# A change to a kernel

A Trainium2 kernel in raw Bass. Each change is traced through the code before it is run; then its result is given, and at the end why.

## The inputs

From the reference program:

~~~python
kernel_name = 'mk_lm_tower_d1_tok_ids512_r4_1aec15'
~~~

The reference program's inputs, by name, type and shape:

~~~text
x: int32 [8, 256]
fside_BSS_pre_trace: float32 [8, 256, 256]
fside_BSS_post_trace: float32 [8, 256, 256]
fside_BSS_attention: float32 [8, 256, 256]
L0_tok_latent_pre_weight: float32 [1, 256, 256]
L0_tok_latent_post_weight: float32 [1, 256, 256]
L0_tok_latent_pre_tau_s: float32 [1, 256, 256]
L0_tok_latent_post_tau_s: float32 [1, 256, 256]
L0_tok_v_w: float32 [128, 256]
L0_tok_v_b: float32 [128]
L0_attn_W_qkvb: float32 [1544, 128]
L0_attn_W_o: float32 [128, 512]
L0_attn_ln_g: float32 [128]
L0_attn_ln_b: float32 [128]
L0_ffn_and_w1: float32 [160, 160]
L0_ffn_and_b1: float32 [160]
L0_ffn_and_w2: float32 [160, 160]
L0_ffn_and_b2: float32 [160]
L0_ffn_or_w1: float32 [160, 160]
L0_ffn_or_b1: float32 [160]
L0_ffn_or_w2: float32 [160, 160]
L0_ffn_or_b2: float32 [160]
L0_ffn_xor_w1: float32 [160, 160]
L0_ffn_xor_b1: float32 [160]
L0_ffn_xor_w2: float32 [160, 160]
L0_ffn_xor_b2: float32 [160]
~~~

## The kernel

This version passes the check below. Parts that the changes do not touch are left out, as marked.

~~~python
from contextlib import ExitStack
import numpy as np
import concourse.bass as bass
from concourse import mybir
F32 = mybir.dt.float32
I32 = mybir.dt.int32
ALU = mybir.AluOpType
ACT = mybir.ActivationFunctionType
AX_X = mybir.AxisListType.X
P = 128
STEPS = 8
NEUR = 256
E = 128
HEADS, DH = 8, 64
NT = STEPS * NEUR // P
NPT = P // STEPS
HALVES = NEUR // P
SB = 2
CH = STEPS // SB
FEAT = 2 * 2 * DH
XW = 2 * DH + 2
QW = 4
NQ = P // 32
COMP = 2 * HEADS * STEPS + 3 * HEADS
OFF_SUM, OFF_BETA = 2 * HEADS * STEPS, 2 * HEADS * STEPS + 2 * HEADS
GE = 160
HID = 3 * GE
GIN = 8
DT = 0.001
EPS = 1e-5
ROUND = 12582912.0
C_ID, C_M16, C_M4, C_CAUS, C_RAMP, C_IOTA, C_STRI = 0, 128, 144, 148, 212, 276, 292
C_ALL = 356
PAIRS = NT // 2
ROWS_AHEAD = 4
GROUPS = NT // 4
TWO_PAIRS = 31
def av(t, off, *dims, parts=P, p0=0):
    a = t[:]
    step = a.ap[0][0]
    return bass.AP(a.tensor, a.offset + p0 * step + off, [[step, parts]] + [list(d) for d in dims])
def build(nc, spk_rows, spk_cols, pre, post, att, wpre, wpost, tpre, tpost, vwT, vb, wqkvT, woT, lng, lnb,
          w1, w2, b2, consts, out):
    ctx = ExitStack()
    with ctx:
        def sb(name, shape, dt=F32):
            return ctx.enter_context(nc.sbuf_tensor(name, shape, dt))
        def sem(name):
            return ctx.enter_context(nc.semaphore(name))
        cst = sb("cst", [P, C_ALL])
        X = sb("X", [P, 2, 2 * HEADS * XW])
        spk_i = X[:, 0, 0:STEPS * NEUR].bitcast(I32)
        vst = sb("vst", [P, NT * HEADS * DH])
        attT = vst[:, 0:2 * NEUR * STEPS]
        spk_f = vst[:, 2 * NEUR * STEPS:3 * NEUR * STEPS]
        spk_m = vst[:, 3 * NEUR * STEPS:4 * NEUR * STEPS]
        col_i = sb("col_i", [P, HALVES * STEPS], I32)
        col_f = sb("col_f", [P, HALVES * STEPS])
        col_m = sb("col_m", [P, HALVES * STEPS])
        lat = sb("lat", [P, 4, HALVES * NEUR])
        F = sb("F", [P, 2, 2 * HEADS * FEAT])
        FT = sb("FT", [P, HEADS, 2, 2, P])
# ... lines 63 to 85 left out
        xs = sb("xs", [P, 2, P])
        comp = sb("comp", [P, 2, COMP])
        gmask = sb("gmask", [P, 2 * HEADS * 32])
        cc = sb("cc", [P, STEPS * COMP])
        rsum = sb("rsum", [P, STEPS, 2 * HEADS])
        beta = sb("beta", [P, STEPS, HEADS])
        bk = sb("bk", [P, STEPS, HEADS])
        gn = sb("gn", [P, STEPS * HEADS * STEPS])
        an = sb("an", [P, STEPS * HEADS * STEPS])
        inv = sb("inv", [P, STEPS * HEADS * STEPS])
        prod = sb("prod", [P, 2, HEADS * STEPS * STEPS])
        nn = sb("nn", [P, STEPS * HEADS * STEPS])
        den = sb("den", [P, STEPS * HEADS])
        wc = sb("wc", [P, STEPS * HEADS * STEPS])
        wt = sb("wt", [P, 2, 2, HEADS * STEPS])
        wexp = X[:].rearrange("p u w -> p (u w)")[:, 0:4 * HEADS * P].rearrange("p (w u h t) -> p w u h t", w=2, u=2,
                                                                               h=HEADS)
        F_flat = F[:].rearrange("p u w -> p (u w)")
        vs = F_flat[:, 0:2048].rearrange("p (w u n) -> p w u n", w=2, u=2)
        oT = F_flat[:, 2048:4096].rearrange("p (w u c t) -> p w u c t", w=2, u=2, c=4)
        junk = F_flat[:, 4096:4096 + 12 * GE].rearrange("p (n e) -> p n e", e=GE)
        z_all = FT_flat[:, 0:NT * E]
        h2_all = FT_flat[:, NT * E:2 * NT * E]
        xa = sb("xa", [P, 2 * E])
        xn = sb("xn", [P, 2 * E])
        bits = sb("bits", [P, 2 * 64])
        top = sb("top", [P, 8])
        rem = sb("rem", [P, 8])
        U = sb("U", [P, 2, 2, GIN])
        UT = sb("UT", [GIN, 2, 2, P])
        w1s = sb("w1s", [GIN, 2, HID])
        w2s = sb("w2s", [P, HID])
        b2s = sb("b2s", [P, 3])
        opm = sb("opm", [P, 4, 3])
        nop = sb("nop", [P, 4, 3])
        anyop = sb("anyop", [P, 4])
        act2 = sb("act2", [P, 4])
        y = sb("y", [P, 4, 2, 3])
        res = sb("res", [P, 8])
        hot = sb("hot", [P, 8 * 16])
        comp_d = nc.dram_tensor("comp_scratch", (NT * P, COMP), F32, kind="Internal").ap()
        w_d = nc.dram_tensor("w_scratch", (NT * P, HEADS * STEPS), F32, kind="Internal").ap()
        pqk = ctx.enter_context(nc.psum_tensor("pqk", [P, 1024], F32))
        pv = ctx.enter_context(nc.psum_tensor("pv", [P, 512], F32))
        ptr = ctx.enter_context(nc.psum_tensor("ptr", [P, 2, 512], F32))
        pgr = ctx.enter_context(nc.psum_tensor("pgr", [P, 2, 512], F32))
        pms = ctx.enter_context(nc.psum_tensor("pms", [P, 512], F32))
        ident = cst[:, C_ID:C_ID + P]
        pback = [pms, pv]
        phid = [pqk[:], pgr[:].rearrange("p u n -> p (u n)")]
        s_cst, s_tau, s_wgt, s_spk, s_w = (sem(n) for n in (
            "consts_in", "taus_in", "latent_weights_in", "spikes_in", "weights_in"))
        s_trace = [sem(f"trace_in{k}") for k in range(CH)]
        s_exp = sem("latent_exp_done")
        s_lat = sem("latents_ready")
        s_dve = sem("vector_step")
        s_prod, s_pre, s_dpost = sem("pool_products"), sem("pre_trace_ready"), sem("post_trace_decayed")
        s_anew, s_atr, s_aev = sem("attention_new"), sem("attention_transposed"), sem("attention_evacuated")
        s_hmm, s_hev, s_htr, s_htok = sem("h_product"), sem("h_evacuated"), sem("h_transposed"), sem("h_in_tokens")
        s_var, s_rstd, s_hb = sem("variance_ready"), sem("rstd_ready"), sem("h_plus_bias_ready")
        s_x, s_xtr, s_xT = sem("x_ready"), sem("x_transposed"), sem("xT_ready")
        s_xs, s_qk, s_v = sem("x_staged"), sem("qk_product"), sem("v_product")
        s_bev = sem("beta_evacuated")
        s_relu, s_vev = sem("relu_done"), sem("v_evacuated")
        s_f, s_ftr, s_fev = sem("features_ready"), sem("features_transposed"), sem("features_evacuated")
        s_gram, s_comp = sem("gram_ready"), sem("blocks_ready")
        s_cout = [sem("blocks_stored0"), sem("blocks_stored1")]
        s_cused = sem("blocks_read")
        s_cin, s_wc, s_wout = sem("blocks_loaded"), sem("mix_weights_solved"), sem("mix_weights_stored")
        s_bload = [sem("back_tiles_loaded0"), sem("back_tiles_loaded1")]
        s_wexp = sem("mix_weights_expanded")
        s_oT, s_oTs, s_y, s_xa = sem("out_product"), sem("out_evacuated"), sem("wo_product"), sem("residual_added")
        s_bvar, s_brstd = sem("back_variance"), sem("back_rstd")
        s_u, s_ut, s_uts = sem("mlp_in_ready"), sem("mlp_in_transposed"), sem("mlp_in_evacuated")
        s_hid, s_mlp = sem("hidden_ready"), sem("hidden_used")
        s_res, s_out = sem("result_ready"), sem("result_stored")
        s_settled = sem("wait_carried")
        block = ctx.enter_context(nc.Block())
        def settled(eng):
            eng.sem_inc(s_settled, 1)
        @block.sync
        def _(sp):
            for credit_of, n in ((s_anew, 4), (s_atr, 2), (s_aev, 2), (s_v, 2),
                                 (s_relu, 1), (s_vev, 1), (s_f, 32), (s_ftr, 16), (s_fev, 2), (s_comp, 2),
                                 (s_cout[0], 16), (s_cout[1], 16),
                                 (s_oT, 3), (s_y, 3), (s_oTs, 2), (s_wexp, 3), (s_xa, 2), (s_hid, 3), (s_ut, 2),
                                 (s_uts, 2), (s_mlp, 2)):
                sp.sem_inc(credit_of, n)
            sp.dma_start(lat[:, 2, :], tpre.rearrange("(f p) j -> p f j", p=P)).then_inc(s_tau, 16)
            sp.dma_start(lat[:, 3, :], tpost.rearrange("(f p) j -> p f j", p=P)).then_inc(s_tau, 16)
            sp.dma_start(lat[:, 0, :], wpre.rearrange("(f p) j -> p f j", p=P)).then_inc(s_wgt, 16)
            sp.dma_start(lat[:, 1, :], wpost.rearrange("(f p) j -> p f j", p=P)).then_inc(s_wgt, 16)
            with sp.Fori(0, HALVES) as hf:
                for k in range(CH):
                    sp.wait_ge(s_anew, hf * CH + k + 1)
                    settled(sp)
                    for n, src in enumerate((pre, post, att)):
                        sp.dma_start(trace[k][n].rearrange("p (b j) -> p b j", b=SB),
                                     src[SB * k:SB * k + SB, bass.ds(hf * P, P), :].rearrange("b p j -> p b j")
                                     ).then_inc(s_trace[k], 16)
            def store_blocks(t, u):
                sp.wait_ge(s_comp, t + (1 + 2))
                settled(sp)
                sp.wait_ge(s_vev, t + (1 + 1))
                settled(sp)
                sp.dma_start(comp_d[bass.ds(t * P, P), :], comp[:, u, :]).then_inc(s_cout[u], 16)
            def by_neuron(dram, hf):
                return dram[hf * (NT * P // 2):(hf + 1) * (NT * P // 2), :].rearrange("(p s) c -> p (s c)", s=STEPS)
            for hf in range(HALVES):
                with sp.Fori(0, NT // 4) as m:
                    for u in range(2):
                        store_blocks(m * 2 + (hf * (NT // 2) + u), u)
                for u in range(2):
                    sp.wait_ge(s_cout[u], hf * 64 + (64 + 16))
                if hf:
                    sp.wait_ge(s_cused, hf)
                sp.dma_start(cc[:], by_neuron(comp_d, hf)).then_inc(s_cin, 16)
            def store_mix_weights(hf):
                sp.wait_ge(s_wc, hf + 1)
                sp.dma_start(by_neuron(w_d, hf), wc[:]).then_inc(s_wout, 16)
                sp.wait_ge(s_wout, 16 * (hf + 1))
            def load(p, w):
                sp.wait_ge(s_wexp, p * 2 + 1)
                settled(sp)
                sp.wait_ge(s_oT, p * 2 + 1)
                settled(sp)
                for u in range(2):
                    sp.dma_start(wt[:, w, u, :], w_d[bass.ds((p * 2 + u) * P, P), :]).then_inc(s_bload[w], 16)
                    sp.dma_start(vs[:, w, u, :], av(vst, (p * 2 + u) * 512, [1, 512])).then_inc(s_bload[w], 16)
            def store(b):
                sp.wait_ge(s_res, b + 1)
                for t in range(4 * b, 4 * b + 4):
                    sp.dma_start(out[:, t * NPT:(t + 1) * NPT, :].rearrange("t i e -> i t e"),
                                 z_all[:, t * E:(t + 1) * E]).then_inc(s_out, 16)
            sp.wait_ge(s_f, 32 + 16 * NT)
            sp.wait_ge(s_ftr, 16 + 8 * NT)
            store_mix_weights(0)
            for p in range(PAIRS):
                if p == PAIRS // 2:
                    store_mix_weights(1)
                load(p, p % 2)
                if p % 2 and p > 4:
                    store((p - 5) // 2)
            for b in range((PAIRS - 4) // 2, PAIRS // 2):
                store(b)
            sp.wait_ge(s_out, 16 * NT)
        @block.gpsimd
        def _(pool):
            pool.wait_ge(s_lat, 1)
            with pool.Fori(0, HALVES) as hf:
                for k in range(CH):
                    u = k % 2
                    c = hf * CH + k
                    pool.wait_ge(s_trace[k], hf * 48 + 48)
                    pool.wait_ge(s_anew, c + 3)
                    settled(pool)
                    nc.gpsimd.tensor_tensor(dec_post[u].rearrange("p (b j) -> p b j", b=SB),
                                            trace[k][1].rearrange("p (b j) -> p b j", b=SB),
                                            av(lat, hf * NEUR + 3 * 512, [0, SB], [1, NEUR]),
                                            ALU.mult).then_inc(s_dpost, 1)
                    nc.gpsimd.tensor_tensor(new_pre[u].rearrange("p (b j) -> p b j", b=SB),
                                            trace[k][0].rearrange("p (b j) -> p b j", b=SB),
                                            av(lat, hf * NEUR + 2 * 512, [0, SB], [1, NEUR]), ALU.mult)
                    nc.gpsimd.tensor_tensor(inc_pre[u].rearrange("p (b j) -> p b j", b=SB),
                                            av(spk_f, SB * k * NEUR, [NEUR, SB], [1, NEUR]),
                                            av(lat, hf * NEUR, [0, SB], [1, NEUR]), ALU.mult).then_inc(s_prod, 1)
                    pool.wait_ge(s_prod, c + 1)
                    nc.gpsimd.tensor_tensor(new_pre[u], new_pre[u], inc_pre[u], ALU.add).then_inc(s_pre, 1)
            pool.wait_ge(s_w, 16 * 9)
            with pool.Fori(0, 2) as m:
                g0 = m * 2
                for u in range(2):
                    pool.wait_ge(s_var, g0 + (u + 1))
                    nc.gpsimd.tensor_tensor(rstd[:, u, :], veps[:, u, :], mhalf[:], ALU.pow).then_inc(s_rstd, 1)
                    nc.gpsimd.tensor_tensor(av(hb_tok, (g0 + u) * 512, [E, 4], [1, E]),
                                            h_st[:, u, :].rearrange("p (t e) -> p t e", e=E),
                                            av(bet, 0, [0, 4], [1, E]), ALU.add).then_inc(s_hb, 1)
            def expand(p, w, u):
                if u == 0:
                    pool.wait_ge(s_bload[w], (p - w) * 32 + 64)
                    pool.wait_ge(s_oT, p * 2 + 1)
                nc.gpsimd.tensor_tensor(wexp[:, w, u].rearrange("p h (i t) -> p h i t", t=STEPS),
                                        av(wt, (2 * w + u) * 64, [STEPS, HEADS], [0, NPT], [1, STEPS]),
                                        av(cst, C_M16, [0, HEADS], [1, NPT], [0, STEPS]),
                                        ALU.mult).then_inc(s_wexp, 1)
            def power(p, n):
                pool.wait_ge(s_bvar, p * 2 + (n + 1))
                nc.gpsimd.tensor_tensor(rstd[:, n, 0:2], veps[:, n, 0:2], mhalf[:, 0:2], ALU.pow).then_inc(s_brstd, 1)
            for p in range(2):
                expand(p, p, 0)
                expand(p, p, 1)
            with pool.Fori(0, PAIRS // 2 - 1) as m:
                for w in range(2):
                    p = m * 2 + w
                    power(p, 0)
                    power(p, 1)
                    expand(p + 2, w, 0)
                    expand(p + 2, w, 1)
            for p in range(PAIRS - 2, PAIRS):
                power(p, 0)
                power(p, 1)
        @block.scalar
        def _(act):
            act.dma_start(spk_i, spk_rows.partition_broadcast(P)).then_inc(s_spk, 16)
            act.dma_start(col_i[:], spk_cols.rearrange("(f p) b -> p f b", p=P)).then_inc(s_spk, 16)
            act.dma_start(cst[:], consts).then_inc(s_cst, 16)
            act.dma_start(vw[:], vwT.rearrange("(c p) e -> p c e", p=P)).then_inc(s_w, 16)
            act.dma_start(vbias[:], vb).then_inc(s_w, 16)
            act.dma_start(wqkv[:], wqkvT).then_inc(s_w, 16)
            act.dma_start(wo[:], woT.rearrange("(c p) e -> p c e", p=P)).then_inc(s_w, 16)
            act.dma_start(gam[:], lng.partition_broadcast(P)).then_inc(s_w, 16)
            act.dma_start(bet[:], lnb.partition_broadcast(P)).then_inc(s_w, 16)
            act.dma_start(w1s[:], w1.rearrange("r k n -> k r n")).then_inc(s_w, 16)
            act.dma_start(w2s[:], w2.partition_broadcast(P)).then_inc(s_w, 16)
            act.dma_start(b2s[:], b2.partition_broadcast(P)).then_inc(s_w, 16)
            act.wait_ge(s_tau, 32)
            nc.scalar.activation(lat[:, 2:4, :], lat[:, 2:4, :], ACT.Exp, scale=-1.0).then_inc(s_exp, 1)
            act.wait_ge(s_exp, 1)
            nc.scalar.activation(lat[:, 2:4, :], lat[:, 2:4, :], ACT.Exp, scale=-DT).then_inc(s_exp, 1)
            act.wait_ge(s_wgt, 32)
            nc.scalar.activation(lat[:, 0:2, :], lat[:, 0:2, :], ACT.Exp).then_inc(s_exp, 1)
            def evacuate_attention(c):
                hf, k = divmod(c, CH)
                act.wait_ge(s_atr, c + (1 + 2))
                for b in range(SB):
                    last = nc.scalar.activation(
                        av(attT, hf * (P * STEPS) + SB * k + b, [NEUR * STEPS, 2], [STEPS, P]),
                        ptr[:, c % 2, b * NEUR:(b + 1) * NEUR].rearrange("p (c i) -> p c i", c=2), ACT.Copy)
                last.then_inc(s_aev, 1)
            def evacuate_h(g):
                act.wait_ge(s_hmm, g + 1)
                if g >= 2:
                    act.wait_ge(s_htr, g - 1)
                nc.scalar.activation(hT[:, g % 2, :], pgr[:, g % 2, :], ACT.Identity,
                                     bias=vbias[:]).then_inc(s_hev, 1)
            def keep_x(g):
                act.wait_ge(s_x, g + 1)
                nc.scalar.activation(av(x_tok, g * 512, [1, 512]), x_st[:, g % 2, :], ACT.Copy)
                act.wait_ge(s_xtr, g + 1)
                nc.scalar.activation(av(xT, g * 512, [1, 512]), pms[:], ACT.Copy).then_inc(s_xT, 1)
                act.wait_ge(s_xT, g + 1)
            def stage(t, u):
                act.wait_ge(s_v, t + 1)
                nc.scalar.activation(xs[:, u, :], av(xT, t * P, [1, P]), ACT.Copy).then_inc(s_xs, 1)
            def evacuate_qkv(t, u):
                xv = X[:, u, :].rearrange("p (j w) -> p j w", w=XW)
                qk = pqk[:].rearrange("p (j d) -> p j d", d=DH)
                act.wait_ge(s_qk, t + 1)
                act.wait_ge(s_f, t * 16 + 16)
                for first, sign in ((2, 1.0), (2 + DH, -1.0)):
                    for js in (slice(0, HEADS), slice(HEADS, 2 * HEADS)):
                        nc.scalar.activation(xv[:, js, first:first + DH], qk[:, js], ACT.Relu, scale=sign)
                        yield
                nc.scalar.activation(xv[:, :, 0:2], qk[:, :, DH - 2:DH], ACT.Relu, scale=-1.0).then_inc(s_relu, 1)
                yield
                act.wait_ge(s_v, t + (1 + 2))
                act.wait_ge(s_cout[u], (t - u) * 8 + 16)
                nc.scalar.activation(comp[:, u, OFF_BETA:COMP], pms[:, 0:HEADS], ACT.Exp,
                                     scale=-1.0).then_inc(s_bev, 1)
                yield
                nc.scalar.activation(av(vst, t * 512, [1, 512]), pv[:], ACT.Copy).then_inc(s_vev, 1)
                yield
            def evacuate_features(t, between=iter(()), heads=range(HEADS)):
                for h in heads:
                    act.wait_ge(s_ftr, t * 8 + (16 + h + 1))
                    nc.scalar.activation(FT[:, h].rearrange("p r q t -> p (r q t)"), ptr[:, h % 2, :],
                                         ACT.Copy).then_inc(s_fev, 1)
                    next(between, None)
            def some(steps, n):
                for _ in range(n):
                    next(steps)
            for c in range(CH + 1):
                evacuate_attention(c)
            act.wait_ge(s_w, 16 * 9)
            evacuate_h(0)
            evacuate_attention(CH + 1)
            evacuate_h(1)
            evacuate_attention(CH + 2)
            keep_x(0)
            stage(0, 0)
            stage(1, 1)
            qkv = evacuate_qkv(0, 0)
# ... lines 368 to 394 left out
            def evacuate_out(p, w):
                for u in range(2):
                    act.wait_ge(s_oT, p * 2 + (u + 1 + 3))
                    act.wait_ge(s_y, p * 2 + 1)
                    nc.scalar.activation(oT[:, w, u].rearrange("p c t -> p (c t)"), ptr[:, u, :],
                                         ACT.Copy).then_inc(s_oTs, 1)
            def evacuate_mlp_in(p, w):
                act.wait_ge(s_ut, p + (1 + 2))
                act.wait_ge(s_hid, p * 2 + 1)
                nc.scalar.activation(UT[:, w].rearrange("k u t -> k (u t)"), pback[w][0:GIN, 2 * P:4 * P],
                                     ACT.Copy).then_inc(s_uts, 1)
# ... lines 406 to 414 left out
        def _(dve):
            count = [0, 0]
            def step(ins):
                ins.then_inc(s_dve, 1)
                count[1] += 1
                return count[0] + count[1]
            def link(ins, meanwhile=iter(())):
                done = step(ins)
                next(meanwhile, None)
                dve.wait_ge(s_dve, done)
            nc.vector.memset(mhalf[:], -0.5)
            nc.vector.memset(U[:], 1.0)
            dve.wait_ge(s_spk, 32)
            nc.vector.tensor_copy(spk_f, spk_i)
            nc.vector.tensor_scalar(spk_m, spk_i, 0.0, None, ALU.not_equal)
            nc.vector.tensor_copy(col_f[:], col_i[:])
            nc.vector.tensor_scalar(col_m[:], col_i[:], 0.0, None, ALU.not_equal)
            dve.wait_ge(s_exp, 3)
            link(nc.vector.tensor_scalar(lat[:, 0:2, :], lat[:, 0:2, :], DT, None, ALU.mult))
            nc.vector.memset(rstd[:], 0.0).then_inc(s_lat, 1)
            def form_attention(c):
                hf, k = divmod(c, CH)
                u = c % 2
                def halves(out_, in0, col, in1, in0_fixed=None, op=ALU.add):
                    for b in range(SB):
                        js = slice(b * NEUR, (b + 1) * NEUR)
                        last = nc.vector.scalar_tensor_tensor(
                            out_[:, js], in0_fixed if in0_fixed is not None else in0[:, js],
                            av(col, hf * STEPS + SB * k + b, [1, 1]), in1[:, js], ALU.mult, op)
                    return last
                dve.wait_ge(s_dpost, c + 1)
                link(halves(new_post, None, col_f, dec_post[u], av(lat, hf * NEUR + 512, [1, NEUR])))
                link(nc.vector.tensor_tensor(mix, new_post, spk_m[:, SB * k * NEUR:SB * (k + 1) * NEUR], ALU.mult))
                dve.wait_ge(s_pre, c + 1)
# ... lines 449 to 454 left out
            def h_statistics(g):
                u = g % 2
                dve.wait_ge(s_htr, g + 1)
                if g >= 2:
                    dve.wait_ge(s_hb, g - 1)
                nc.vector.tensor_copy(h_st[:, u, :], pms[:])
                for t in range(4):
                    last = nc.vector.bn_stats(stat[:, t, :], pms[:, t * E:(t + 1) * E])
                last.then_inc(s_htok, 1)
                dve.wait_ge(s_htok, g + 1)
                for t in range(4):
                    last = nc.vector.bn_aggr(mv[:, u, t, :], stat[:, t, :])
                link(last)
                nc.vector.tensor_scalar(veps[:, u, :], mv[:, u, :, 1], EPS, None, ALU.add).then_inc(s_var, 1)
            def h_normalise(g):
                u = g % 2
                dve.wait_ge(s_rstd, g + 1)
                if g >= 2:
                    dve.wait_ge(s_xT, g - 1)
                for t in range(4):
                    last = nc.vector.tensor_scalar(x_st[:, u, t * E:(t + 1) * E], h_st[:, u, t * E:(t + 1) * E],
                                                   mv[:, u, t, 0:1], rstd[:, u, t:t + 1], ALU.subtract, ALU.mult)
                last.then_inc(s_x, 1)
            for c in range(CH + 2):
                form_attention(c)
            h_statistics(0)
            form_attention(CH + 2)
            h_normalise(0)
            form_attention(CH + 3)
            h_statistics(1)
            def features(t, u, js=range(2 * HEADS)):
                dve.wait_ge(s_relu, t + (1 + 1))
                dve.wait_ge(s_ftr, t * 8 + 8)
                dve.wait_ge(s_cout[u], (t - u) * 8 + 16)
                for j in js:
                    base = u * 2 * HEADS * XW + j * XW
                    nc.vector.scalar_tensor_tensor(
                        F[:, u, j * FEAT:(j + 1) * FEAT].rearrange("p (r d) -> p r d", r=2),
                        av(X, base + 2, [0, 2], [1, 2 * DH]), 1.0, av(X, base, [1, 2], [1, 2 * DH]),
                        ALU.mult, ALU.mult,
                        accum_out=comp[:, u, OFF_SUM + j:OFF_SUM + j + 1]).then_inc(s_f, 1)
            def blocks(t, u):
                dve.wait_ge(s_comp, t + 2)
                dve.wait_ge(s_gram, t + 1)
                link(nc.vector.tensor_tensor(gmask[:].rearrange("p (j i t) -> p j i t", i=QW, t=STEPS),
                                             pgr[:, u, :].rearrange("p (j i t) -> p j i t", i=QW, t=STEPS),
                                             av(cst, C_M4, [0, 2 * HEADS], [1, QW], [0, STEPS]), ALU.mult))
                nc.vector.tensor_reduce(comp[:, u, 0:OFF_SUM].rearrange("p (j t) -> p j t", t=STEPS),
                                        av(gmask, 0, [32, 2 * HEADS], [1, STEPS], [STEPS, QW]), AX_X,
                                        ALU.add).then_inc(s_comp, 1)
            T3 = STEPS * HEADS
            def solve_setup(hf):
                if hf:
                    dve.wait_ge(s_wc, hf)
                nc.vector.memset(nn[:], 0.0)
                link(nc.vector.memset(inv[:], 0.0))
                nc.vector.memset(av(inv, 0, [65, STEPS], [8, HEADS]), 1.0)
                dve.wait_ge(s_cin, hf * 16 + 16)
                ccv = cc[:].rearrange("p (s c) -> p s c", c=COMP)
                nc.vector.reciprocal(rsum[:], ccv[:, :, OFF_SUM:OFF_BETA])
                link(nc.vector.tensor_scalar(beta[:], ccv[:, :, OFF_BETA:COMP], 1.0, None, ALU.add))
                rk = av(rsum, 0, [0, STEPS], [2, HEADS], [2 * HEADS, STEPS])
                gv = gn[:].rearrange("p (t h s) -> p t h s", t=STEPS, h=HEADS)
                an_v = an[:].rearrange("p (t h s) -> p t h s", t=STEPS, h=HEADS)
                nc.vector.reciprocal(beta[:], beta[:])
                nc.vector.tensor_tensor(gv, av(cc, 0, [1, STEPS], [16, HEADS], [COMP, STEPS]), rk, ALU.mult)
                link(nc.vector.tensor_tensor(an_v, av(cc, 8, [1, STEPS], [16, HEADS], [COMP, STEPS]), rk, ALU.mult))
                nc.vector.tensor_tensor(bk[:], beta[:], av(rsum, 0, [2 * HEADS, STEPS], [2, HEADS]),
                                        ALU.mult).then_inc(s_cused, 1)
                link(nc.vector.tensor_tensor(an_v, an_v, av(rsum, 1, [2 * HEADS, STEPS], [2, HEADS], [0, STEPS]),
                                             ALU.mult))
                nc.vector.tensor_tensor(gv, gv, av(bk, 0, [HEADS, STEPS], [1, HEADS], [0, STEPS]), ALU.mult)
                link(nc.vector.tensor_tensor(an_v, an_v, av(cst, C_CAUS, [STEPS, STEPS], [0, HEADS], [1, STEPS]),
                                             ALU.mult))
                link(nc.vector.tensor_tensor(gv, gv, av(cst, C_STRI, [STEPS, STEPS], [0, HEADS], [1, STEPS]),
                                             ALU.mult))
                nc.vector.memset(av(gn, 0, [65, STEPS], [8, HEADS]), -1.0)
                link(nc.vector.tensor_reduce(den[:], an[:].rearrange("p (a s) -> p a s", s=STEPS), AX_X, ALU.add))
                link(nc.vector.tensor_scalar(den[:], den[:], EPS, None, ALU.add))
                link(nc.vector.reciprocal(den[:], den[:]))
                link(nc.vector.tensor_scalar(den[:], den[:], float(DH) ** -0.5, None, ALU.mult))
            def products(b, coef, t, n):
                return nc.vector.tensor_tensor(av(prod, b * 512, [n * n, HEADS], [n, n], [1, n]),
                                               av(inv, 0, [8, HEADS], [1, n], [T3, n]),
                                               av(coef, t * T3, [8, HEADS], [0, n], [1, n]), ALU.mult)
            def row(dst, b, t, n, negate):
                return nc.vector.tensor_reduce(av(dst, t * T3, [8, HEADS], [1, n]),
                                               av(prod, b * 512, [n * n, HEADS], [n, n], [1, n]), AX_X, ALU.add,
                                               negate=negate)
            def solve_rows(t, n):
                products(0, gn, t, n)
                link(products(1, an, t - 1, n))
                row(inv, 0, t, n, True)
                link(row(nn, 1, t - 1, n, False))
            def solve_end(hf):
                if hf:
                    dve.wait_ge(s_wout, 16 * hf)
                link(products(1, an, STEPS - 1, STEPS))
                link(row(nn, 1, STEPS - 1, STEPS, False))
                link(nc.vector.tensor_tensor(nn[:].rearrange("p (a u) -> p a u", u=STEPS),
                                             nn[:].rearrange("p (a u) -> p a u", u=STEPS),
                                             av(den, 0, [1, STEPS * HEADS], [0, STEPS]), ALU.mult))
                nc.vector.tensor_tensor(wc[:].rearrange("p (u h t) -> p u h t", u=STEPS, h=HEADS),
                                        av(nn, 0, [1, STEPS], [8, HEADS], [T3, STEPS]),
                                        av(beta, 0, [HEADS, STEPS], [1, HEADS], [0, STEPS]),
                                        ALU.mult).then_inc(s_wc, 1)
            def looped(passes, links):
                assert count[1] - before == links, count[1] - before
                count[:] = [0, before + passes * links]
            HT = NT // 2
            dve.wait_ge(s_atr, 2 + CH * HALVES)
            features(0, 0, range(HEADS))
            h_normalise(1)
            features(0, 0, range(HEADS, 2 * HEADS))
            h_statistics(2)
            features(1, 1, range(HEADS))
            h_normalise(2)
            features(1, 1, range(HEADS, 2 * HEADS))
            h_statistics(3)
            blocks(0, 0)
            features(2, 0, range(HEADS))
            h_normalise(3)
            features(2, 0, range(HEADS, 2 * HEADS))
            blocks(1, 1)
            before = count[1]
            with dve.Fori(0, HT // 2 - 1) as m:
                t0 = m * 2
                count[0] = t0
                for u in range(2):
                    features(t0 + (u + 3), 1 - u)
                    blocks(t0 + (u + 2), u)
            looped(HT // 2 - 1, 2)
            features(HT + 1, 1)
            blocks(HT, 0)
            solve_setup(0)
            before = count[1]
            with dve.Fori(0, HT // 2 - 1) as m:
                count[0] = m * 6
                for u in range(2):
                    features(m * 2 + (HT + 2 + u), u)
                    blocks(m * 2 + (HT + 1 + u), 1 - u)
                    solve_rows(m * 2 + (u + 1), STEPS)
            looped(HT // 2 - 1, 6)
# ... lines 598 to 600 left out
            def w2v(t):
                return t.rearrange("p (u e) -> p u e", u=2)
            def stats(src, n, meanwhile=iter(())):
                for u in range(2):
                    last = nc.vector.bn_stats(stat[:, u, :], src[:, u * E:(u + 1) * E])
                link(last, meanwhile)
                settled(dve)
                for u in range(2):
                    last = nc.vector.bn_aggr(mv[:, n, u, :], stat[:, u, :])
                link(last)
                nc.vector.tensor_scalar(veps[:, n, 0:2], mv[:, n, 0:2, 1], EPS, None, ALU.add).then_inc(s_bvar, 1)
            def second_layer(p):
                dve.wait_ge(s_mlp, p * 2 + 2)
# ... lines 614 to 624 left out
            def some(steps, n):
                for _ in range(n):
                    next(steps, None)
            def two_norms(p, w, mlp):
                dve.wait_ge(s_y, p * 2 + (2 + 3))
                nc.vector.tensor_tensor(xa[:], av(x_tok, p * 2 * E, [1, 2 * E]), pback[w][:, 0:2 * E],
                                        ALU.add).then_inc(s_xa, 1)
                dve.wait_ge(s_xa, p + (1 + 2))
                stats(xa, 0)
# ... lines 634 to 640 left out
                for u in range(2):
                    last = nc.vector.scalar_tensor_tensor(av(h2_all, p * 2 * E + u * E, [1, E]),
                                                          xn[:, u * E:(u + 1) * E], rstd[:, 0, u:u + 1],
                                                          av(hb_tok, p * 2 * E + u * E, [1, E]), ALU.mult, ALU.add)
                link(last, mlp)
                settled(dve)
# ... lines 647 to 654 left out
                link(nc.vector.scalar_tensor_tensor(w2v(bits[:]), av(z_all, p * 2 * E + 16, [E, 2], [1, 64]), 0.5,
                                                    av(cst, C_RAMP, [0, 2], [1, 64]), ALU.is_gt, ALU.mult), mlp)
                link(nc.vector.tensor_reduce(top[:], bits[:].rearrange("p (n b) -> p n b", b=16), AX_X, ALU.max), mlp)
                rest = step(nc.vector.tensor_scalar(rem[:], top[:], -1.0, 16.0, ALU.mult, ALU.add))
                dve.wait_ge(s_ut, p + 1)
                nc.vector.tensor_copy(U[:, w, :, 4:7], av(z_all, p * 2 * E + 1, [E, 2], [1, 3]))
# ... lines 661 to 666 left out
            def finish(b):
                zb = b * 4 * E
                link(nc.vector.tensor_scalar(opm[:], av(z_all, zb + 1, [E, 4], [1, 3]), 0.5, None, ALU.is_gt))
                nc.vector.tensor_reduce(anyop[:], opm[:], AX_X, ALU.max)
                nc.vector.tensor_scalar(act2[:], av(z_all, zb, [E, 4]), 0.5, 2.0, ALU.is_ge, ALU.mult)
                link(nc.vector.tensor_scalar(nop[:], opm[:], -1.0, 1.0, ALU.mult, ALU.add))
                dve.wait_ge(s_mlp, b * 4 + (4 + 2))
                nc.vector.tensor_tensor(y[:].rearrange("p v r o -> p (v r) o"), y[:].rearrange("p v r o -> p (v r) o"),
                                        av(b2s, 0, [0, 8], [1, 3]), ALU.add)
                nc.vector.tensor_tensor(opm[:, :, 1], opm[:, :, 1], nop[:, :, 0], ALU.mult)
                nc.vector.tensor_tensor(opm[:, :, 2], nop[:, :, 0], nop[:, :, 1], ALU.mult)
                link(nc.vector.tensor_tensor(act2[:], act2[:], anyop[:], ALU.mult))
                link(nc.vector.tensor_tensor(y[:], y[:], av(opm, 0, [3, 4], [0, 2], [1, 3]), ALU.mult))
                link(nc.vector.tensor_reduce(res[:], y[:].rearrange("p v r o -> p (v r) o"), AX_X, ALU.add))
                link(nc.vector.tensor_scalar(res[:], res[:], -1.0, 16.0, ALU.max, ALU.min))
                link(nc.vector.tensor_scalar(res[:], res[:], ROUND, ROUND, ALU.add, ALU.subtract))
                link(nc.vector.tensor_scalar(res[:], res[:], 0.0, 15.0, ALU.max, ALU.min))
                link(nc.vector.tensor_tensor(hot[:].rearrange("p (a k) -> p a k", k=16),
                                             av(cst, C_IOTA, [0, 8], [1, 16]), av(res, 0, [1, 8], [0, 16]),
                                             ALU.is_equal))
                hv = hot[:].rearrange("p (v k) -> p v k", k=32)
                link(nc.vector.tensor_tensor(hv, hv, av(act2, 0, [1, 4], [0, 32]), ALU.mult))
                zo = av(z_all, zb + 80, [E, 4], [1, 32])
                link(nc.vector.tensor_tensor(zo, zo, hv, ALU.add))
                nc.vector.tensor_tensor(av(z_all, zb, [1, 4 * E]), av(h2_all, zb, [1, 4 * E]),
                                        av(z_all, zb, [1, 4 * E]), ALU.add).then_inc(s_res, 1)
            y_pair = [0]
            def back(p, w):
                y_pair[0] = 1 - w
                two_norms(p, w, second_layer(p - 1))
# ... lines 697 to 720 left out
        def _(pe):
            mm, tr = nc.tensor.matmul, nc.tensor.transpose
            pe.wait_ge(s_cst, 16)
            def transpose_attention(c):
                pe.wait_ge(s_anew, c + (1 + 4))
                pe.wait_ge(s_aev, c + 1)
                for n in range(4):
                    last = tr(ptr[:, c % 2, n * P:(n + 1) * P], anew[c % 2][:, n * P:(n + 1) * P], ident)
                last.then_inc(s_atr, 1)
            def h_product(g):
                pe.wait_ge(s_aev, 2 + CH * (1 + g // 2))
                if g >= 2:
                    pe.wait_ge(s_hev, g - 1)
                for c in range(2):
                    last = mm(pgr[:, g % 2, :], vw[:, c, :], av(attT, g * 512 + c * NEUR * STEPS, [1, 512]),
                              start=(c == 0), stop=(c == 1))
                last.then_inc(s_hmm, 1)
            def h_transpose(g, betas=0):
                pe.wait_ge(s_hev, g + 1)
                if g:
                    pe.wait_ge(s_xT, g)
                if betas:
                    pe.wait_ge(s_bev, betas)
                for t in range(4):
                    last = tr(pms[:, t * P:(t + 1) * P], hT[:, g % 2, t * P:(t + 1) * P], ident)
                last.then_inc(s_htr, 1)
            def x_transpose(g, betas=0):
                pe.wait_ge(s_x, g + 1)
                if betas:
                    pe.wait_ge(s_bev, betas)
                for t in range(4):
                    last = tr(pms[:, t * P:(t + 1) * P], x_st[:, g % 2, t * P:(t + 1) * P], ident)
                last.then_inc(s_xtr, 1)
            def project_qk(t, u):
                pe.wait_ge(s_xs, t + 1)
                pe.wait_ge(s_relu, t + 1)
                for n in range(2):
                    last = mm(pqk[:, n * 512:(n + 1) * 512], xs[:, u, :], wqkv[:, n * 512:(n + 1) * 512],
                              start=True, stop=True)
                last.then_inc(s_qk, 1)
            def project_v(t, u):
                pe.wait_ge(s_vev, t + 1)
                mm(pv[:], xs[:, u, :], wqkv[:, 1024:1536], start=True, stop=True)
                mm(pms[:, 0:HEADS], xs[:, u, :], wqkv[:, 1536:1544], start=True, stop=True).then_inc(s_v, 1)
            def gram(t, u, h):
                pe.wait_ge(s_fev, t * 8 + (h + 1 + 2))
                if h == 0:
                    pe.wait_ge(s_comp, t + 1)
                for g in range(NQ):
                    for r in range(2):
                        last = mm(pgr[32 * g:32 * g + 32, u, h * 64:(h + 1) * 64], FT[:, h, r, 0, 32 * g:32 * g + 32],
                                  av(FT, h * 512 + r * 256 + 32 * g, [P, 2], [1, 32]), start=(r == 0), stop=(r == 1))
                if h == HEADS - 1:
                    last.then_inc(s_gram, 1)
            def transpose_head(t, u, h):
                pe.wait_ge(s_f, t * 16 + (32 + 2 * h + 2))
                pe.wait_ge(s_fev, t * 8 + (h + 1))
                for r in range(2):
                    for q in range(2):
                        src = (2 * h + q) * FEAT + r * 2 * DH
                        last = tr(ptr[:, h % 2, (2 * r + q) * P:(2 * r + q + 1) * P], F[:, u, src:src + P], ident)
                last.then_inc(s_ftr, 1)
            def head(t, u, h):
                transpose_head(t, u, h)
                gram(t, u, h - 1)
            def front(t, u):
                transpose_head(t, u, 0)
                project_qk(t + 1, 1 - u)
                project_v(t + 1, 1 - u)
                gram(t - 1, 1 - u, HEADS - 1)
                for h in range(1, HEADS):
                    head(t, u, h)
# ... lines 793 to 859 left out
            def first_layer(p, w):
                pe.wait_ge(s_u, p + 1)
                for u in range(2):
                    last = mm(pback[w][0:GIN, (2 + u) * P:(3 + u) * P], U[:, w, u, :], ident, start=True, stop=True)
                last.then_inc(s_ut, 1)
                pe.wait_ge(s_uts, p + (1 + 2))
                for u in range(2):
                    pe.wait_ge(s_mlp, p * 2 + (u + 1))
                    for r in range(2):
                        last = mm(phid[u][:, r * 512:r * 512 + HID], UT[:, w, u, :], w1s[:, r, :], start=True, stop=True)
                    last.then_inc(s_hid, 1)
# ... lines 871 to 878 left out
def constants():
    c = np.zeros((P, C_ALL), np.float32)
    p = np.arange(P)
    c[p, C_ID + p] = 1
    c[p, C_M16 + p // STEPS] = 1
    c[p, C_M4 + p % 32 // STEPS] = 1
    t = np.arange(STEPS)
    c[:, C_CAUS:C_CAUS + 64] = (t[None, :] <= t[:, None]).astype(np.float32).reshape(-1)
    c[:, C_STRI:C_STRI + 64] = (t[None, :] < t[:, None]).astype(np.float32).reshape(-1)
    c[:, C_RAMP:C_RAMP + 64] = np.tile(16 - np.arange(16), 4)
    c[:, C_IOTA:C_IOTA + 16] = np.arange(16)
    return c
def kernel(**inputs):
# ... lines 892 to 898 left out
    w1 = np.zeros((2, GIN, HID), np.float32)
    for n, op in enumerate(ffn.values()):
        cols = slice(n * GE, (n + 1) * GE)
        for r in range(2):
# ... lines 903 to 905 left out
    arrays = {
        "spk_rows": a["x"].reshape(-1), "spk_cols": a["x"].T,
        "pre": a["fside_BSS_pre_trace"], "post": a["fside_BSS_post_trace"], "att": a["fside_BSS_attention"],
        "wpre": a["L0_tok_latent_pre_weight"][0], "wpost": a["L0_tok_latent_post_weight"][0],
# ... lines 910 to 912 left out
        "w2": np.concatenate([op["w2"][:, 64] for op in ffn.values()]),
        "b2": np.concatenate([op["b2"][64:65] for op in ffn.values()]), "consts": constants(),
    }
    arrays = {k: np.ascontiguousarray(v) for k, v in arrays.items()}
    nc = bacc.Bacc("TRN2", target_bir_lowering=False, num_devices=1)
    args = [nc.dram_tensor(k, v.shape, mybir.dt.from_np(v.dtype), kind="ExternalInput").ap()
            for k, v in arrays.items()]
    out = nc.dram_tensor("out", (STEPS, NEUR, E), F32, kind="ExternalOutput").ap()
# ... lines 921 to 923 left out
~~~

## The check

Each version is built for the chip and then run in the instruction-level simulator with its race detector on. The run must end, and the outputs must be finite and agree with the reference within bounds. A version can fail by a data race, a semaphore race, a deadlock, NaN or inf, wrong values, a read of memory that it has not written, or a refusal by the build. The simulator fills memory that was never written with NaN and refuses most reads of bytes that still belong to an earlier tile.

## Change 1, to the kernel above

~~~diff
--- before.py
+++ after.py
@@ -151,6 +151,7 @@
         s_gram, s_comp = sem("gram_ready"), sem("blocks_ready")
         s_cout = [sem("blocks_stored0"), sem("blocks_stored1")]
         s_cused = sem("blocks_read")
+        s_scale, s_gstep, s_gn = sem("solve_scales_ready"), sem("pool_solve_step"), sem("gn_ready")
         s_cin, s_wc, s_wout = sem("blocks_loaded"), sem("mix_weights_solved"), sem("mix_weights_stored")
         s_bload = [sem("back_tiles_loaded0"), sem("back_tiles_loaded1")]
         s_wexp = sem("mix_weights_expanded")
@@ -198,7 +199,7 @@
                 for u in range(2):
                     sp.wait_ge(s_cout[u], hf * 64 + (64 + 16))
                 if hf:
-                    sp.wait_ge(s_cused, hf)
+                    sp.wait_ge(s_cused, 2 * hf)
                 sp.dma_start(cc[:], by_neuron(comp_d, hf)).then_inc(s_cin, 16)
             def store_mix_weights(hf):
                 sp.wait_ge(s_wc, hf + 1)
@@ -231,6 +232,9 @@
             sp.wait_ge(s_out, 16 * NT)
         @block.gpsimd
         def _(pool):
+            pool.dma_start(spk_i, spk_rows.partition_broadcast(P)).then_inc(s_spk, 16)
+            pool.dma_start(col_i[:], spk_cols.rearrange("(f p) b -> p f b", p=P)).then_inc(s_spk, 16)
+            pool.dma_start(cst[:], consts).then_inc(s_cst, 16)
             pool.wait_ge(s_lat, 1)
             with pool.Fori(0, HALVES) as hf:
                 for k in range(CH):
@@ -260,6 +264,18 @@
                     nc.gpsimd.tensor_tensor(av(hb_tok, (g0 + u) * 512, [E, 4], [1, E]),
                                             h_st[:, u, :].rearrange("p (t e) -> p t e", e=E),
                                             av(bet, 0, [0, 4], [1, E]), ALU.add).then_inc(s_hb, 1)
+            for hf in range(HALVES):
+                pool.wait_ge(s_scale, hf + 1)
+                gv = gn[:].rearrange("p (t h s) -> p t h s", t=STEPS, h=HEADS)
+                factors = (av(rsum, 0, [0, STEPS], [2, HEADS], [2 * HEADS, STEPS]),
+                           av(bk, 0, [HEADS, STEPS], [1, HEADS], [0, STEPS]),
+                           av(cst, C_STRI, [STEPS, STEPS], [0, HEADS], [1, STEPS]))
+                for n, factor in enumerate(factors):
+                    nc.gpsimd.tensor_tensor(gv, gv if n else av(cc, 0, [1, STEPS], [16, HEADS], [COMP, STEPS]), factor,
+                                            ALU.mult).then_inc(s_gstep, 1)
+                    pool.wait_ge(s_gstep, 3 * hf + n + 1)
+                nc.gpsimd.memset(av(gn, 0, [65, STEPS], [8, HEADS]), -1.0).then_inc(s_gn, 1)
+                pool.sem_inc(s_cused, 1)
             def expand(p, w, u):
                 if u == 0:
                     pool.wait_ge(s_bload[w], (p - w) * 32 + 64)
@@ -286,9 +302,12 @@
                 power(p, 1)
         @block.scalar
         def _(act):
-            act.dma_start(spk_i, spk_rows.partition_broadcast(P)).then_inc(s_spk, 16)
-            act.dma_start(col_i[:], spk_cols.rearrange("(f p) b -> p f b", p=P)).then_inc(s_spk, 16)
-            act.dma_start(cst[:], consts).then_inc(s_cst, 16)
+            act.wait_ge(s_tau, 32)
+            nc.scalar.activation(lat[:, 2:4, :], lat[:, 2:4, :], ACT.Exp, scale=-1.0).then_inc(s_exp, 1)
+            act.wait_ge(s_exp, 1)
+            nc.scalar.activation(lat[:, 2:4, :], lat[:, 2:4, :], ACT.Exp, scale=-DT).then_inc(s_exp, 1)
+            act.wait_ge(s_wgt, 32)
+            nc.scalar.activation(lat[:, 0:2, :], lat[:, 0:2, :], ACT.Exp).then_inc(s_exp, 1)
             act.dma_start(vw[:], vwT.rearrange("(c p) e -> p c e", p=P)).then_inc(s_w, 16)
             act.dma_start(vbias[:], vb).then_inc(s_w, 16)
             act.dma_start(wqkv[:], wqkvT).then_inc(s_w, 16)
@@ -298,12 +317,6 @@
             act.dma_start(w1s[:], w1.rearrange("r k n -> k r n")).then_inc(s_w, 16)
             act.dma_start(w2s[:], w2.partition_broadcast(P)).then_inc(s_w, 16)
             act.dma_start(b2s[:], b2.partition_broadcast(P)).then_inc(s_w, 16)
-            act.wait_ge(s_tau, 32)
-            nc.scalar.activation(lat[:, 2:4, :], lat[:, 2:4, :], ACT.Exp, scale=-1.0).then_inc(s_exp, 1)
-            act.wait_ge(s_exp, 1)
-            nc.scalar.activation(lat[:, 2:4, :], lat[:, 2:4, :], ACT.Exp, scale=-DT).then_inc(s_exp, 1)
-            act.wait_ge(s_wgt, 32)
-            nc.scalar.activation(lat[:, 0:2, :], lat[:, 0:2, :], ACT.Exp).then_inc(s_exp, 1)
             def evacuate_attention(c):
                 hf, k = divmod(c, CH)
                 act.wait_ge(s_atr, c + (1 + 2))
@@ -514,25 +527,22 @@
                 nc.vector.reciprocal(rsum[:], ccv[:, :, OFF_SUM:OFF_BETA])
                 link(nc.vector.tensor_scalar(beta[:], ccv[:, :, OFF_BETA:COMP], 1.0, None, ALU.add))
                 rk = av(rsum, 0, [0, STEPS], [2, HEADS], [2 * HEADS, STEPS])
-                gv = gn[:].rearrange("p (t h s) -> p t h s", t=STEPS, h=HEADS)
                 an_v = an[:].rearrange("p (t h s) -> p t h s", t=STEPS, h=HEADS)
-                nc.vector.reciprocal(beta[:], beta[:])
-                nc.vector.tensor_tensor(gv, av(cc, 0, [1, STEPS], [16, HEADS], [COMP, STEPS]), rk, ALU.mult)
+                link(nc.vector.reciprocal(beta[:], beta[:]))
+                nc.vector.tensor_tensor(bk[:], beta[:], av(rsum, 0, [2 * HEADS, STEPS], [2, HEADS]),
+                                        ALU.mult).then_inc(s_scale, 1)
                 link(nc.vector.tensor_tensor(an_v, av(cc, 8, [1, STEPS], [16, HEADS], [COMP, STEPS]), rk, ALU.mult))
-                nc.vector.tensor_tensor(bk[:], beta[:], av(rsum, 0, [2 * HEADS, STEPS], [2, HEADS]),
-                                        ALU.mult).then_inc(s_cused, 1)
                 link(nc.vector.tensor_tensor(an_v, an_v, av(rsum, 1, [2 * HEADS, STEPS], [2, HEADS], [0, STEPS]),
                                              ALU.mult))
-                nc.vector.tensor_tensor(gv, gv, av(bk, 0, [HEADS, STEPS], [1, HEADS], [0, STEPS]), ALU.mult)
                 link(nc.vector.tensor_tensor(an_v, an_v, av(cst, C_CAUS, [STEPS, STEPS], [0, HEADS], [1, STEPS]),
                                              ALU.mult))
-                link(nc.vector.tensor_tensor(gv, gv, av(cst, C_STRI, [STEPS, STEPS], [0, HEADS], [1, STEPS]),
-                                             ALU.mult))
-                nc.vector.memset(av(gn, 0, [65, STEPS], [8, HEADS]), -1.0)
-                link(nc.vector.tensor_reduce(den[:], an[:].rearrange("p (a s) -> p a s", s=STEPS), AX_X, ALU.add))
+                last = nc.vector.tensor_reduce(den[:], an[:].rearrange("p (a s) -> p a s", s=STEPS), AX_X, ALU.add)
+                last.then_inc(s_cused, 1)
+                dve.wait_ge(s_cused, 2 * hf + 1)
                 link(nc.vector.tensor_scalar(den[:], den[:], EPS, None, ALU.add))
                 link(nc.vector.reciprocal(den[:], den[:]))
                 link(nc.vector.tensor_scalar(den[:], den[:], float(DH) ** -0.5, None, ALU.mult))
+                dve.wait_ge(s_gn, hf + 1)
             def products(b, coef, t, n):
                 return nc.vector.tensor_tensor(av(prod, b * 512, [n * n, HEADS], [n, n], [1, n]),
                                                av(inv, 0, [8, HEADS], [1, n], [T3, n]),
~~~

### Trace

1. The hunks, in order.
 - New semaphores s_scale, s_gstep, s_gn.
 - SP's wait before reloading cc becomes `sp.wait_ge(s_cused, 2 * hf)`.
 - The DMAs of spk_i, col_i and cst move from the scalar queue to the gpsimd queue (s_spk, s_cst).
 - A gpsimd loop over hf forms gn from cc, rsum, bk and cst, then increments s_gn and s_cused.
 - The scalar stream runs its three Exp activations on lat before its weight DMAs (s_tau, s_wgt, s_exp, s_w).
 - solve_setup drops its four gn operations, links beta's reciprocal, increments s_scale at bk, puts s_cused on the den reduce, waits on s_cused in place of a link, and waits on s_gn at the end.

2. Moved input DMAs. s_spk still collects 2 x 16, and vector waits 32 before reading spk_i and col_i. s_cst collects 16, and pe waits 16 before its first transpose. spk_i lies in X, whose later writers come behind vector's read of spk_i through the attention chain. Can the new gpsimd read of cst (C_STRI) precede the load? Gpsimd first waits s_scale, which vector raises in solve_setup, after `dve.wait_ge(s_atr, 2 + CH * HALVES)`. SP's credits give s_atr only 2, so the remaining 8 come from pe, behind its s_cst wait. The load is ordered first.

3. Scalar reorder. `act.wait_ge(s_tau, 32)` needs SP's two tau DMAs, and s_wgt 32 needs SP's two weight DMAs; SP issues all four after its credits with no wait. s_exp reaches 1, 2, 3, and vector waits 3. The second and third activations write different slices of lat, columns 2:4 and 0:2. The nine s_w DMAs still follow, and every printed first use on scalar and gpsimd waits `16 * 9`. Closed, with no cycle.

4. Reload of cc. Old count: one s_cused per half. New count: one from vector's reduce and one from gpsimd's sem_inc, so 2 per half. For hf = 1, SP waits 2. Vector's half-1 increment cannot help meet it, because solve_setup(1) first waits `s_cin` >= 32, which is the very load SP is holding. So 2 means both half-0 increments. Vector's last cc read is the linked an_v multiply, done before the reduce. Gpsimd's only cc read is n = 0, and `pool.wait_ge(s_gstep, 1)` passes before the sem_inc. Both readers are finished, so this wait is sound.

5. The gpsimd gn chain. For hf = 0 the waits are s_scale 1, then s_gstep 1, 2, 3; for hf = 1, s_scale 2, then 4, 5, 6. Each in-place multiply reads gn only after the preceding one has completed, and the memset of the diagonals (offset 65 per t, 8 per h) follows the third wait. The Trainium skill warns that successive Pool instructions are no barrier between Q7 cores; here each core stays on its own partitions, and waits stand between them anyway. All operands of the three multiplies are SBUF fp32 with three free dims, the form already used by expand. GpSimd touches no PSUM in this loop.

6. Inputs of that chain. rsum is written by a reciprocal, after which a linked beta operation and then the linked beta reciprocal finish. bk reads the completed beta and rsum, and its completion raises s_scale. Gpsimd's reads of cc, rsum and bk therefore follow their writers. For hf = 1, could vector overwrite rsum or bk while gpsimd still reads them for half 0? The end of solve_setup(0) has `dve.wait_ge(s_gn, 1)`, and s_gn is raised by the memset, behind all three factors. Could gpsimd overwrite gn while vector's half-0 rows read it? Each solve_rows product on gn is followed by a link on a later vector operation before solve_setup(1) can raise s_scale to 2. Closed.

7. The replaced link on den. The lines are:
 `last = nc.vector.tensor_reduce(den[:], ...)`, `last.then_inc(s_cused, 1)`, `dve.wait_ge(s_cused, 2 * hf + 1)`, then `tensor_scalar(den[:], den[:], EPS, ...)`.
 The old form was a link on s_dve, which only vector increments. Now s_cused has a second incrementer, `pool.sem_inc(s_cused, 1)`. Question: which increment meets the wait?
 Half 0: s_cused starts at 0, since it is not in SP's credit list. Vector waits for 1. The reduce supplies 1; gpsimd also supplies 1.
 Is gpsimd's increment ordered after vector's reduce or its wait? Gpsimd's only cross-engine condition in this iteration is `s_scale` >= 1, raised by bk, which precedes the three vector operations on an. From there gpsimd waits only on its own s_gstep. Nothing printed makes gpsimd wait for the reduce or for the wait after it.
 Half 1: the value starts at 2, vector waits for 3, and again either increment supplies it.
 So the wait can be met by the wrong increment on both halves.

8. Consequence for den. If gpsimd's increment arrives first, the EPS add may begin while the reduce is still writing den. The Trainium skill's Vector page states that the DRAIN does not make a same-engine read after write safe without a semaphore. On typical timing, gpsimd runs three multiplies over 512 elements, each slower than vector's, plus waits, while vector runs two multiplies beyond bk's neighbour and one reduce. The reduce probably increments first, so the values would probably be right, and an overlap on den may not be realised in the run. The ambiguity of the wait itself does not depend on that timing.

9. Remaining places. The later `wait_ge(s_gn, hf + 1)` has one incrementer and is unambiguous. s_scale likewise has only vector. The looped link counts are untouched, since solve_setup sits outside the Fori bodies. Gpsimd now holds expand until half 1's s_scale; the call of solve_setup(1) and the vector back loop are in lines left out, so whether that call precedes vector's first need of power cannot be read from the print.

10. Weighing. The moved loads, the cc reload and the gn hand-over close. The certain fault is step 7: one threshold on s_cused, two unordered increments that can each meet it, met first in solve_setup(0). The possible overlap on den is its consequence and depends on schedule. The forecast is a report by the race detector on the semaphore s_cused.

Verdict before the run: it fails with a semaphore race (chance of passing: 5 in 100).

### Result

The version failed with a semaphore race.

~~~text
SemaphoreRace: Pool (I-433) increments semaphore 141:blocks_read from 1 to 2 and is not ordered after DVE (I-1366)'s wait for it >= 1, which can be met by DVE (I-1364) (incremented it to 1) and also by this update: on hardware the wait may pass after either.
~~~

## Trying a fix

Step 7 found this fault. Pool (I-433) is `pool.sem_inc(s_cused, 1)`; DVE (I-1366) is `dve.wait_ge(s_cused, 2 * hf + 1)`; DVE (I-1364) is the reduce into `den`. Semaphore 141 is `blocks_read`. The wait needs a count that only Vector raises, as `s_dve` gives.

~~~diff
--- before.py
+++ after.py
@@ -537,7 +537,6 @@
                 link(nc.vector.tensor_tensor(an_v, an_v, av(cst, C_CAUS, [STEPS, STEPS], [0, HEADS], [1, STEPS]),
                                              ALU.mult))
-                last = nc.vector.tensor_reduce(den[:], an[:].rearrange("p (a s) -> p a s", s=STEPS), AX_X, ALU.add)
-                last.then_inc(s_cused, 1)
-                dve.wait_ge(s_cused, 2 * hf + 1)
+                link(nc.vector.tensor_reduce(den[:], an[:].rearrange("p (a s) -> p a s", s=STEPS), AX_X, ALU.add))
+                dve.sem_inc(s_cused, 1)
                 link(nc.vector.tensor_scalar(den[:], den[:], EPS, None, ALU.add))
                 link(nc.vector.reciprocal(den[:], den[:]))
~~~

Vector again waits on `s_dve` for the reduce, and raises `s_cused` only after that wait. SP's `s_cused` wait for 2 counts both half-0 increments, and the half-1 increments come behind the load it guards. The extra link lies outside the loops whose links are asserted. The remaining risk is the unprinted place of `solve_setup(1)`: if Vector needs `power` earlier, Pool deadlocks at `s_scale`. A pass is still more likely. Chance of passing: 82 in 100.

The patched version passed the check.

The run confirms that the reported race is gone and that no deadlock followed; the patched version was not run on a chip. The patch cures the fault and keeps Pool's gn chain, giving up only the shared counter as the reduce's completion wait. "The wait needs a count that only Vector raises" is too strong: ordering Pool's increment after Vector's wait would also do. The forecast's deadlock risk, and its claim that the extra link lies outside the asserted loops in `solve_setup(1)` too, rested on left-out lines.

## Why change 1 failed

For a wait for at least a count, an increment that it did not count is safe when it is ordered after the wait, or after the increments that the wait counted; Pool's was ordered after neither. Before the change, `link` counted on s_dve, which Vector alone increments. A chip could be harmed if Pool came first: the EPS add could read den while the reduce still writes it.

The trace in hindsight. The forecast was right, and step 7 decided it. Step 4's reading that the reload wait of 2 needs both half-0 increments holds, and the patched version keeps that wait. Step 8's order of arrival, reduce first, was a guess on timing; the message agrees with it for this run. Step 9 left the place of `solve_setup(1)` open because those lines are left out; the patched version keeps Pool's solve loop in the same place and passes, so no deadlock follows from it.

To carry over. For a wait for at least a count, list every increment of the semaphore. Each one that the wait does not count, and by which the wait can also be met in place of a counted one, must be ordered after the wait, or after the increments that the wait counts.
